# Rebalancing set-up and attention work across engines and DMA queues: loads, mask bias, value-tile fills, head selection and FFN weight rescaling

A Trainium2 kernel in raw Bass, reviewed for correctness before it was run.

## The reference

~~~python
import numpy as np
import jax
import jax.numpy as jnp
def _softmax(x, axis=-1):
    return jax.nn.softmax(x, axis=axis)
def _gelu(x):
    return jax.nn.gelu(x, approximate=True)
def _silu(x):
    return jax.nn.silu(x)
def _sigmoid(x):
    return jax.nn.sigmoid(x)
def _layernorm(x, axis=-1, eps=1e-05):
    m = jnp.mean(x, axis=axis, keepdims=True)
    v = jnp.var(x, axis=axis, keepdims=True)
    return (x - m) / jnp.sqrt(v + eps)
def _scatter_add(tgt, idx, src, axis=0):
    return tgt.at[idx].add(src)
def _segment_sum(src, seg, n):
    return jax.ops.segment_sum(src, seg, n)
kernel_name = 'mk_xattn_ffn_d1_seqx_r4_e3fbae'
def setup_inputs(seed: int=0):
    np.random.seed(seed)
    _w = jnp.asarray
    def _rec_inputs():
        import jax
        import jax.numpy as jnp
        _rk = jax.random.key(seed)
        x = -1.394e-06 + 0.9999 * jax.random.normal(jax.random.fold_in(_rk, 1), (8, 100, 256), jnp.float32)
        _lenS = 100 - jax.random.randint(jax.random.fold_in(_rk, 7), (8,), 0, max(1, 100 // 4) + 1, jnp.int32)
        _lenS2 = 361 - jax.random.randint(jax.random.fold_in(_rk, 8), (8,), 0, max(1, 361 // 4) + 1, jnp.int32)
        _ctx_1024P = jax.random.normal(jax.random.fold_in(_rk, 11), (8, 16, 256), jnp.float32)
        _ctx_1024c = jax.random.dirichlet(jax.random.fold_in(_rk, 511), 0.3 * jnp.ones((16,), jnp.float32), (8, 361))
        _ctx_1024t = jnp.einsum('bsk,bkd->bsd', _ctx_1024c, _ctx_1024P)
        _ctx_1024t = _ctx_1024t * jax.lax.rsqrt(jnp.mean(jnp.square(_ctx_1024t)) + 1e-12) * 0.953939
        ctx_1024 = 7.22013e-05 + 1.00017 * (_ctx_1024t + 0.3 * jax.random.normal(jax.random.fold_in(_rk, 611), (8, 361, 256), jnp.float32))
        _validS = jnp.arange(100)[None, :] < _lenS[:, None]
        _validS2 = jnp.arange(361)[None, :] < _lenS2[:, None]
        _causal = jnp.tril(jnp.ones((100, 100), dtype=bool))
        mask_Bx1x1xS2_bk0 = jnp.logical_not(jnp.broadcast_to(_validS2[:, None, None, :], (8, 1, 1, 361)))
        return (x, ctx_1024, mask_Bx1x1xS2_bk0)
    x, ctx_1024, mask_Bx1x1xS2_bk0 = _rec_inputs()
    def _L0_xattn_setup():
        import math
        import jax, jax.numpy as jnp
        import numpy as np
        NUM_BUCKETS = 32
        MAX_DISTANCE = 128
        H = 16
        D_MODEL = 256
        D_K = D_MODEL // H
        def _relative_position_bucket(relative_position):
            nb = NUM_BUCKETS // 2
            buckets = (relative_position > 0).astype(jnp.int32) * nb
            rp = jnp.abs(relative_position)
            max_exact = nb // 2
            is_small = rp < max_exact
            rp_large = max_exact + (jnp.log(jnp.maximum(rp, 1).astype(jnp.float32) / max_exact) / math.log(MAX_DISTANCE / max_exact) * (nb - max_exact)).astype(jnp.int32)
            rp_large = jnp.minimum(rp_large, nb - 1)
            return buckets + jnp.where(is_small, rp, rp_large)
        key = jax.random.key(seed)
        ks = jax.random.split(key, 8)
        B, T_k, T_q = (4, 512, 256)
        std = D_MODEL ** (-0.5)
        inp = {'src': jax.random.normal(ks[0], (B, T_k, D_MODEL), dtype=jnp.float32), 'dst': jax.random.normal(ks[1], (B, T_q, D_MODEL), dtype=jnp.float32), 'mask': jax.random.randint(ks[2], (B, 1, 1, T_k), 0, 2).astype(bool), 'Wq': jax.random.normal(ks[3], (D_MODEL, D_MODEL), dtype=jnp.float32) * std, 'Wk': jax.random.normal(ks[4], (D_MODEL, D_MODEL), dtype=jnp.float32) * std, 'Wv': jax.random.normal(ks[5], (D_MODEL, D_MODEL), dtype=jnp.float32) * std, 'Wo': jax.random.normal(ks[6], (D_MODEL, D_MODEL), dtype=jnp.float32) * std, 'rel_bias': jax.random.normal(ks[7], (H, NUM_BUCKETS), dtype=jnp.float32) * NUM_BUCKETS ** (-0.5)}
        return inp
    _L0_xattn_all = _L0_xattn_setup()
    _L0_xattn_in = {k: v for k, v in _L0_xattn_all.items() if k in ('Wq', 'Wk', 'Wv', 'Wo', 'rel_bias')}
    del _L0_xattn_all
    def _L0_ffn_setup():
        import jax, jax.numpy as jnp
        import numpy as np
        BLOCK = 32
        W_BITS = 4
        ACT_BITS = 16
        def act_qdq(x):
            qmax = 2.0 ** (ACT_BITS - 1) - 1.0
            scale = jnp.maximum(jnp.max(jnp.abs(x)) / qmax, 1e-12)
            return jnp.clip(jnp.round(x / scale), -qmax - 1.0, qmax) * scale
        def fixed_qdq_u16(x):
            scale = 1.0 / 65536.0
            return jnp.clip(jnp.round(x / scale), 0.0, 65535.0) * scale
        def lpbq_dequant(w):
            O, I = w.shape
            qmax = 2.0 ** (W_BITS - 1) - 1.0
            wb = w.reshape(O, I // BLOCK, BLOCK)
            s = jnp.maximum(jnp.max(jnp.abs(wb), axis=-1, keepdims=True) / qmax, 1e-12)
            wq = jnp.clip(jnp.round(wb / s), -qmax - 1.0, qmax) * s
            return wq.reshape(O, I)
        key = jax.random.key(seed)
        k1, k2, k3, k4 = jax.random.split(key, 4)
        B, S, H, I = (2, 1024, 256, 768)
        x = jax.random.normal(k1, (B, S, H), jnp.float32)
        w_gate = jax.random.normal(k2, (I, H), jnp.float32) * 0.02
        w_up = jax.random.normal(k3, (I, H), jnp.float32) * 0.02
        w_down = jax.random.normal(k4, (H, I), jnp.float32) * 0.02
        return {'x': x, 'w_gate': w_gate, 'w_up': w_up, 'w_down': w_down}
    _L0_ffn_all = _L0_ffn_setup()
    _L0_ffn_in = {k: v for k, v in _L0_ffn_all.items() if k in ('w_gate', 'w_up', 'w_down')}
    del _L0_ffn_all
    return {'x': x, 'ctx_1024': ctx_1024, 'mask_Bx1x1xS2_bk0': mask_Bx1x1xS2_bk0, 'L0_xattn_Wq': _L0_xattn_in['Wq'], 'L0_xattn_Wk': _L0_xattn_in['Wk'], 'L0_xattn_Wv': _L0_xattn_in['Wv'], 'L0_xattn_Wo': _L0_xattn_in['Wo'], 'L0_xattn_rel_bias': _L0_xattn_in['rel_bias'], 'L0_ffn_w_gate': _L0_ffn_in['w_gate'], 'L0_ffn_w_up': _L0_ffn_in['w_up'], 'L0_ffn_w_down': _L0_ffn_in['w_down']}
def reference(x, ctx_1024, mask_Bx1x1xS2_bk0, L0_xattn_Wq, L0_xattn_Wk, L0_xattn_Wv, L0_xattn_Wo, L0_xattn_rel_bias, L0_ffn_w_gate, L0_ffn_w_up, L0_ffn_w_down):
    import jax
    import jax.numpy as jnp
    def _L0_xattn_ref(src, dst, mask, Wq, Wk, Wv, Wo, rel_bias):
        import math
        import jax, jax.numpy as jnp
        import numpy as np
        NUM_BUCKETS = 32
        MAX_DISTANCE = 128
        H = 16
        D_MODEL = 256
        D_K = D_MODEL // H
        def _relative_position_bucket(relative_position):
            nb = NUM_BUCKETS // 2
            buckets = (relative_position > 0).astype(jnp.int32) * nb
            rp = jnp.abs(relative_position)
            max_exact = nb // 2
            is_small = rp < max_exact
            rp_large = max_exact + (jnp.log(jnp.maximum(rp, 1).astype(jnp.float32) / max_exact) / math.log(MAX_DISTANCE / max_exact) * (nb - max_exact)).astype(jnp.int32)
            rp_large = jnp.minimum(rp_large, nb - 1)
            return buckets + jnp.where(is_small, rp, rp_large)
        B, T_k, _ = src.shape
        T_q = dst.shape[1]
        q = (dst @ Wq.T).reshape(B, T_q, H, D_K)
        k = (src @ Wk.T).reshape(B, T_k, H, D_K)
        v = (src @ Wv.T).reshape(B, T_k, H, D_K)
        scores = jnp.einsum('bqhd,bkhd->bhqk', q, k)
        rel_pos = jnp.arange(T_k)[None, :] - jnp.arange(T_q)[:, None]
        rp_bucket = _relative_position_bucket(rel_pos)
        bias = rel_bias[:, rp_bucket]
        scores = scores + bias[None]
        scores = jnp.where(mask, scores, -1000000000.0)
        attn = jax.nn.softmax(scores, axis=-1)
        out = jnp.einsum('bhqk,bkhd->bqhd', attn, v).reshape(B, T_q, H * D_K)
        return out @ Wo.T
    def _L0_ffn_ref(x, w_gate, w_up, w_down):
        import jax, jax.numpy as jnp
        import numpy as np
        BLOCK = 32
        W_BITS = 4
        ACT_BITS = 16
        def act_qdq(x):
            qmax = 2.0 ** (ACT_BITS - 1) - 1.0
            scale = jnp.maximum(jnp.max(jnp.abs(x)) / qmax, 1e-12)
            return jnp.clip(jnp.round(x / scale), -qmax - 1.0, qmax) * scale
        def fixed_qdq_u16(x):
            scale = 1.0 / 65536.0
            return jnp.clip(jnp.round(x / scale), 0.0, 65535.0) * scale
        def lpbq_dequant(w):
            O, I = w.shape
            qmax = 2.0 ** (W_BITS - 1) - 1.0
            wb = w.reshape(O, I // BLOCK, BLOCK)
            s = jnp.maximum(jnp.max(jnp.abs(wb), axis=-1, keepdims=True) / qmax, 1e-12)
            wq = jnp.clip(jnp.round(wb / s), -qmax - 1.0, qmax) * s
            return wq.reshape(O, I)
        x = act_qdq(x)
        up = act_qdq(x @ lpbq_dequant(w_up).T)
        gate = act_qdq(x @ lpbq_dequant(w_gate).T)
        sig = fixed_qdq_u16(jax.nn.sigmoid(gate))
        gate = act_qdq(gate * sig)
        o = act_qdq(gate * up)
        return o @ lpbq_dequant(w_down).T
    x = x + _L0_xattn_ref(ctx_1024, _layernorm(x, axis=-1), mask_Bx1x1xS2_bk0, L0_xattn_Wq, L0_xattn_Wk, L0_xattn_Wv, L0_xattn_Wo, L0_xattn_rel_bias)
    x = x + _L0_ffn_ref(_layernorm(x, axis=-1), L0_ffn_w_gate, L0_ffn_w_up, L0_ffn_w_down)
    return x
_drawn_inputs = setup_inputs
def setup_inputs(seed=0):
    import zlib
    import numpy as np
    out = dict(_drawn_inputs(seed))
    spreads = {}
    factors = {}
    for name, (base, spread) in spreads.items():
        noise = np.random.default_rng([zlib.crc32(name.encode()), seed]).standard_normal(out[name].shape)
        drawn = base * np.exp(spread * noise) if base else spread * noise
        out[name] = jnp.asarray(drawn.astype(out[name].dtype))
    for name, factor in factors.items():
        out[name] = (out[name] * factor).astype(out[name].dtype)
    return out
~~~

## The kernel before

This version passed the check below.

Parts that the change does not touch are left out, as marked.

~~~python
from contextlib import ExitStack
import numpy as np
import concourse.bass as bass
from concourse import mybir
ALU = mybir.AluOpType
ACT = mybir.ActivationFunctionType
AX = mybir.AxisListType
F32 = mybir.dt.float32
F32R = mybir.dt.float32r
BF16 = mybir.dt.bfloat16
I16 = mybir.dt.int16
U16 = mybir.dt.uint16
U8 = mybir.dt.uint8
RMAX = bass.bass_isa.ReduceOp.max
P = 128
B, TQ, TK, DM = 8, 100, 361, 256
H, DK = 16, 16
GH = 4
NG = H // GH
NI = B * NG
NH = NI * GH
KC = DM // P
NT = 3
KT = (TK + NT - 1) // NT
TKE = TK + TK % 2
TKP = NT * KT
CW = TKP + TKP % 2
CSLOTS = 3
HW = 4 * DK
PW = 2 * (HW + DK)
NTOK = B * TQ
HALF = NTOK // 2
FF = 768
FC = FF // P
WBLK = 32
NBLK = FC * DM // WBLK
NREL = TQ + TK - 1
NBUCKET = 32
MASKED = float(2.0 ** 100)
LN_EPS = 1e-5
PRODUCTS = [(0, 0), (0, 1), (1, 0)]
ACT_QMAX = 32767.0
W_QMAX = 7.0
MIN_SCALE = 1e-12
UBITS = 65536.0
ROUND = 1.5 * 2.0 ** 23
FAR_FROM = [8, 12, 16, 23, 32, 46, 64, 91]
def bucket_of(rel):
    dist = abs(rel)
    bucket = dist if dist < 8 else 7 + sum(dist >= d for d in FAR_FROM)
    return bucket + (NBUCKET // 2 if rel > 0 else 0)
def build(nc, x, ctxT, mask, wqT, wkT, wvT, woT, relT, w_gate, w_up, w_down, onehot, hmask, ident, out):
    rel_row = nc.dram_tensor("rel_row", [H, NREL], F32, kind="Internal")
    with ExitStack() as ctx:
        def sb(name, shape, dt=F32):
            return ctx.enter_context(nc.sbuf_tensor(name, shape, dt))
        def sem(name):
            return ctx.enter_context(nc.semaphore(name))
        bank = [ctx.enter_context(nc.psum_tensor(f"bank{n}", [P, 512], F32)) for n in range(8)]
# ... lines 60 to 121 left out
        x_int = region_w[:, 0:KC * NTOK // 2].bitcast(I16).rearrange("p (c n) -> p c n", c=KC)
        loaded = {n: sem(f"loaded_{n}") for n in ("x", "wq", "wk", "wv", "wo", "const", "mask", "ffw")}
        ctx_loaded = [sem(f"ctx_loaded{b}") for b in range(B)]
        relrow_stored, bias_loaded, out_stored = sem("relrow_stored"), sem("bias_loaded"), sem("out_stored")
        dve_step, pool_step = sem("dve_step"), sem("pool_step")
        ln_var, ln_rstd, ln_mean = sem("ln_var"), sem("ln_rstd"), sem("ln_mean")
        xn_even, xn_odd = sem("xn_even"), sem("xn_odd")
        winv_done, wdiv_done, wround_done, ffw_done = sem("winv_done"), sem("wdiv_done"), sem("wround_done"), sem("ffw_done")
        fill_done, mask_done = sem("fill_done"), sem("mask_done")
        pad_done = sem("pad_done")
        wkv_high, wkv_low, ctx_high, ctx_low = sem("wkv_high"), sem("wkv_low"), sem("ctx_high"), sem("ctx_low")
        job_done, act_evac, dve_evac = sem("job_done"), sem("act_evac"), sem("dve_evac")
        qm_high, qm_low, bias_ready, v_ready = sem("qm_high"), sem("qm_low"), sem("bias_ready"), sem("v_ready")
        scores_ready, z_done, prob_ready, t_ready = sem("scores_ready"), sem("z_done"), sem("prob_ready"), sem("t_ready")
        pt_ready = sem("pt_ready")
        o_ready, rsum_done, attn_done = sem("o_ready"), sem("rsum_done"), sem("attn_done")
        wo_made, res_done = sem("wo_made"), sem("res_done")
        w_turned, w_high, w_low = sem("w_turned"), sem("w_high"), sem("w_low")
        x_turned, xint_act, xint_dve = sem("x_turned"), sem("xint_act"), sem("xint_dve")
        x_high, x_low = sem("x_high"), sem("x_low")
        amax_ready, gmax_ready, scale_ready = sem("amax_ready"), sem("gmax_ready"), sem("scale_ready")
        gu_made, gu_copied = sem("gu_made"), sem("gu_copied")
        gint_done = sem("gint_done")
        sig_done, sint_done, h_done = sem("sig_done"), sem("sint_done"), sem("h_done")
        uint_done, hint_done, o_done = sem("uint_done"), sem("hint_done"), sem("o_done")
        oint_done, o_high, o_low = sem("oint_done"), sem("o_high"), sem("o_low")
        down_made, y_done = sem("down_made"), sem("y_done")
        XT_BEFORE = 6
        def of_batch(b):
            return [("k", b, m) for m in range(KC)] + [("v", b, t) for t in range(NT)]
        jobs = []
        for b in range(B):
            if b == XT_BEFORE:
                jobs += [("xT", c, 0) for c in range(B // 2)]
            jobs += of_batch(b)
            if b == 0:
                jobs += [("rel", 0, 0)]
        jobs += [("q", g, hf) for hf in range(2) for g in range(NG)]
        def on_dve(n):
# ... lines 161 to 168 left out
        first_job, last_job = {}, {}
        for n, (kind, _, _) in enumerate(jobs):
            first_job.setdefault(kind, n)
            last_job[kind] = n
        def batch_done(b):
            return jobs.index(("v", b, NT - 1)) + 1
        WGROUPS = 9
        W_GATE, W_UP = 3, 6
        GROUPS = 4 * FC
# ... lines 178 to 181 left out
        FILLS = 7
        TOKENS_AFTER = 4
        SCALES_AFTER, ROUND_AFTER = (1, 2, 3), (5, 6, 7)
        block = ctx.enter_context(nc.Block())
        @block.sync
        def _(sp):
            sp.dma_start(wk_sb, wkT.rearrange("(c p) m -> p c m", p=P)).then_inc(loaded["wk"], 16)
            for b in range(B):
                sp.dma_start(ctxT_sb[:, b], ctxT[:, b]).then_inc(ctx_loaded[b], 16)
                if b == 0:
                    sp.dma_start(onehot_sb[:], onehot).then_inc(loaded["const"], 16)
                    sp.dma_start(rel_sb[:], relT).then_inc(loaded["const"], 16)
            sp.wait_ge(act_evac, first_job["rel"] + 1)
            sp.dma_start(rel_row.ap(), relrow_sb[:]).then_inc(relrow_stored, 16)
            sp.wait_ge(relrow_stored, 16)
            sp.wait_ge(mask_done, 1)
            window = bass.AP(rel_row, 0, [[1, TQ], [NREL, H], [1, TK]])
            sp.dma_start(bias_sb[:], window).then_inc(bias_loaded, 16)
            for c in range(B // 2):
                sp.wait_ge(y_done, 2 * c + 2)
                sp.dma_start(out[:, 2 * c:2 * c + 2, :], x_sb[:, 2 * c:2 * c + 2, :]).then_inc(out_stored, 16)
            sp.wait_ge(out_stored, 16 * (B // 2))
        def turned(c):
            return bank[c][:, 0:4 * TQ].rearrange("p (k n) -> p k n", k=KC)
        def of_tokens(t, c):
            return t[:, :, 2 * c * TQ:2 * (c + 1) * TQ]
        @block.gpsimd
        def _(pool):
            steps = [0]
            def link(ins):
                steps[0] += 1
                ins.then_inc(pool_step, 1)
                pool.wait_ge(pool_step, steps[0])
            pool.dma_start(mask_u8, mask.rearrange("b n -> (b n)").partition_broadcast(TQ)).then_inc(loaded["mask"], 16)
            nc.gpsimd.memset(mhalf[:], -0.5).then_inc(fill_done, 1)
            nc.gpsimd.memset(kst[:, :, TK:].bitcast(F32), 0.0).then_inc(fill_done, 1)
            nc.gpsimd.memset(amax[:], 0.0).then_inc(fill_done, 1)
            def normalize_tokens(c, n):
                bs, b = slice(2 * c, 2 * c + 2), 2 * c + 1
                pool.wait_ge(ln_var, n)
                link(nc.gpsimd.tensor_scalar(veps[:, bs], mv[:, bs, 1], LN_EPS, None, ALU.add))
                nc.gpsimd.tensor_tensor(rstd[:, bs], veps[:, bs], mhalf[:, bs], ALU.pow).then_inc(ln_rstd, 1)
                nc.gpsimd.tensor_scalar(negmean[:, b:b + 1], mv[:, b, 0:1], -1.0, None, ALU.mult).then_inc(ln_mean, 1)
                pool.wait_ge(ln_rstd, n)
                pool.wait_ge(ln_mean, n)
                nc.gpsimd.tensor_scalar(xn[:, b, :], x_sb[:, b, :], negmean[:, b:b + 1], rstd[:, b:b + 1],
                                        ALU.add, ALU.mult).then_inc(xn_odd, 1)
            def context_low(b):
                pool.wait_ge(ctx_high, b + 1)
                nc.gpsimd.tensor_tensor(csplit[:, b % CSLOTS, 1, :, 0:TKP], ctxT_sb[:, b],
                                        csplit[:, b % CSLOTS, 0, :, 0:TKP].bitcast(F32), ALU.subtract).then_inc(ctx_low, 1)
            for b in range(CSLOTS):
                context_low(b)
            pool.wait_ge(loaded["mask"], 16)
            nc.gpsimd.tensor_scalar(mask_add[:].rearrange("p b n -> p (b n)"), mask_u8, -1.0, MASKED,
                                    ALU.add, ALU.mult).then_inc(mask_done, 1)
            context_low(CSLOTS)
            normalize_tokens(0, 1)
            normalize_tokens(1, 2)
            context_low(CSLOTS + 1)
            normalize_tokens(2, 3)
            normalize_tokens(3, 4)
            def select_heads(g, i):
                pool.wait_ge(loaded["const"], 64)
                if not (isinstance(i, int) and i < 2):
                    pool.wait_ge(scores_ready, i * GH - GH)
                nc.gpsimd.tensor_tensor(
                    qm[:, g % 2, 0], qh[:, bass.ds(i, 1), :].bitcast(F32).to_broadcast([P, GH, TQ]),
                    hmask_sb[:].unsqueeze(2).to_broadcast([P, GH, TQ]), ALU.mult).then_inc(qm_high, 1)
            def add_mask(b, g, i):
                for h in (0, GH // 2):
                    taken = i * GH - 2 * GH + h + GH // 2
                    if not isinstance(i, int):
                        taken = pool.to_reg(taken)
                    pool.wait_ge(mask_done, 1)
                    if not (isinstance(i, int) and i < 2):
                        pool.wait_ge(z_done, taken)
                    nc.gpsimd.tensor_tensor(
                        mbias[:, g % 2, h:h + GH // 2], bias_sb[:, g * GH + h:g * GH + h + GH // 2, :],
                        mask_add[:, bass.ds(b, 1), :].to_broadcast([TQ, GH // 2, TK]), ALU.add).then_inc(bias_ready, 1)
            def blocks(m):
                return ffw[:, m, :].rearrange("p (n k) -> p n k", k=WBLK)
            for m in range(3):
                context_low(CSLOTS + 2 + m)
                pool.wait_ge(winv_done, m + 1)
                nc.gpsimd.tensor_tensor(blocks(m), blocks(m), winv[:, m, :].unsqueeze(2).to_broadcast([P, NBLK, WBLK]),
                                        ALU.mult).then_inc(wdiv_done, 1)
            for m in range(3):
                pool.wait_ge(wround_done, m + 1)
                nc.gpsimd.tensor_tensor(blocks(m), blocks(m), wscale[:, m, :].unsqueeze(2).to_broadcast([P, NBLK, WBLK]),
                                        ALU.mult).then_inc(ffw_done, 1)
            pool.wait_ge(job_done, last_job["xT"] + 1)
            pairs = v_st[:].rearrange("p u t a w -> p (u t a) w")
            for at, n, value in ((0, 2 * DK, 0.0), (2 * DK, DK, 1.0), (3 * DK, HW, 0.0), (HW + 3 * DK, DK, 1.0)):
                nc.gpsimd.memset(pairs[:, :, at:at + n], value).then_inc(fill_done, 1)
            pool.wait_ge(ctx_high, B)
            pool.wait_ge(ctx_low, B)
            pool.wait_ge(bias_loaded, 16)
            for g in range(2):
                add_mask(0, g, g)
            pool.wait_ge(act_evac, last_job["q"] + 1)
            pool.wait_ge(dve_evac, dve_after(last_job["q"]))
            for g in range(NG):
                select_heads(g, g)
                if g >= 2:
                    add_mask(0, g, g)
            with nc.gpsimd.Fori(1, B) as b:
                for g in range(NG):
                    select_heads(g, b * NG + g)
                    add_mask(b, g, b * NG + g)
            for c in range(B // 2):
                normalize_tokens(c, B // 2 + c + 1)
            def over_partitions(n):
                pool.wait_ge(amax_ready, n + 1)
                nc.gpsimd.partition_all_reduce(gmax[:, n:n + 1], amax[:, n:n + 1], P, RMAX).then_inc(gmax_ready, 1)
            over_partitions(0)
            over_partitions(1)
            over_partitions(2)
            over_partitions(3)
            over_partitions(4)
        @block.tensor
        def _(pe):
            for n, (kind, a, c) in enumerate(jobs):
                bk = bank[n % 8]
                bank_free(pe, n)
                if kind == "rel":
                    pe.wait_ge(loaded["const"], 64)
                    mm = nc.tensor.matmul(bk[0:H, 0:NREL], rel_sb[:], onehot_sb[:], start=True, stop=True)
                elif kind == "xT":
                    pe.wait_ge(xn_even, a + 1)
                    pe.wait_ge(xn_odd, a + 1)
# ... lines 313 to 316 left out
                elif kind == "q":
                    if n == first_job["q"]:
                        pe.wait_ge(loaded["wq"], 16)
                        pe.wait_ge(act_evac, last_job["xT"] + 1)
                    for k in range(KC):
                        mm = nc.tensor.matmul(bk[:, 0:HALF], wq_sb[:, k, a, :], xT[:, k, c * HALF:(c + 1) * HALF],
                                              start=(k == 0), stop=(k == KC - 1))
                elif kind == "k":
# ... lines 325 to 328 left out
                    for ws, xs in PRODUCTS:
                        for k in range(KC):
                            mm = nc.tensor.matmul(bk[:, 0:TKE], wksplit[:, ws, k, c * P:(c + 1) * P],
                                                  csplit[:, a % CSLOTS, xs, k, 0:TKE], start=(k == 0 and (ws, xs) == PRODUCTS[0]),
                                                  stop=(k == KC - 1 and (ws, xs) == PRODUCTS[-1]))
                elif kind == "v":
                    for ws, xs in PRODUCTS:
                        for k in range(KC):
                            mm = nc.tensor.matmul(bk[0:KT, 0:DM], csplit[:, a % CSLOTS, xs, k, c * KT:(c + 1) * KT],
                                                  wvsplit[:, ws, k, :], start=(k == 0 and (ws, xs) == PRODUCTS[0]),
                                                  stop=(k == KC - 1 and (ws, xs) == PRODUCTS[-1]))
                mm.then_inc(job_done, 1)
            pe.wait_ge(act_evac, len(jobs))
            pe.wait_ge(dve_evac, dve_after(len(jobs) - 1))
            def scores(step2, j, m, i, first):
                bk = bank[j % 4]
                u = (j // GH) % 2
                if j % GH == 0:
                    pe.wait_ge(qm_high, i + 1)
                    pe.wait_ge(qm_low, i + 1)
                if not first:
                    pe.wait_ge(z_done, m - 3)
                for part_no in range(2):
                    mm = nc.tensor.matmul(bk[0:TQ, 0:TKE], qm[:, u, part_no, j % GH, :],
                                          kst[:, bass.ds(i, 1), :].rearrange("p a n -> p (a n)"),
                                          start=(part_no == 0), stop=(part_no == 1))
                mm.then_inc(scores_ready, 1)
            def weigh(p, j):
                i = p * 2 + j // GH
                u, pair, second = j // GH, j % GH // 2, j % 2
                o = bank[6 + u][pair * HW:(pair + 1) * HW, 0:TQ]
                pe.wait_ge(pt_ready, p * 8 + j + 1)
                if j % GH == 0:
                    pe.wait_ge(v_ready, i + 1)
                    if not (isinstance(i, int) and i < 2):
                        pe.wait_ge(attn_done, i - 1)
                for t in range(NT):
                    mm = nc.tensor.matmul(o, v_st[:, u, t, pair, second * HW:(second + 1) * HW],
                                          pT[:, j % 4, t * TQ:(t + 1) * TQ],
                                          start=(not second and t == 0), stop=(bool(second) and t == NT - 1))
                mm.then_inc(o_ready, 1)
            def two_steps(p, last):
                static = isinstance(p, int)
                for j in range(8):
                    if not (last and j + 3 >= 8):
                        m = p * 8 + (j + 3)
                        jj = (j + 3) % 8
# ... lines 376 to 378 left out
                    pe.wait_ge(prob_ready, n + 1)
                    if not (static and n < 2):
                        pe.wait_ge(pt_ready, n - 1)
                    for t in range(NT):
# ... lines 383 to 385 left out
                    if j > 0:
                        weigh(p, j - 1)
                    elif not (static and p == 0):
                        weigh(p - 1, 7)
            pe.wait_ge(fill_done, FILLS)
            pe.wait_ge(pad_done, 1)
            for m in range(3):
                scores(None, m, m, 0, True)
            two_steps(0, False)
            with nc.tensor.Fori(1, NI // 2 - 1) as p:
                two_steps(p, False)
            two_steps(NI // 2 - 1, True)
            weigh(NI // 2 - 1, 7)
            def turn_weights(r):
                m, c = r // 3, r % 3
                bk = bank[4 + r % 4]
                if r >= 4:
                    pe.wait_ge(w_low, r - 3)
                for j in range(4):
                    n = 4 * c + j
                    at = (n % FC) * DM + (n // FC) * P if m < 2 else (n % KC) * FF + (n // KC) * P
                    mm = nc.tensor.transpose(bk[:, j * P:(j + 1) * P], ffw[:, m, at:at + P], ident_sb[:])
                mm.then_inc(w_turned, 1)
            pe.wait_ge(ffw_done, 3)
            pe.wait_ge(pt_ready, NH)
            pe.wait_ge(z_done, NH)
            turn_weights(0)
            turn_weights(1)
            pe.wait_ge(loaded["wo"], 16)
            for c in range(B // 2):
                pe.wait_ge(attn_done, 2 * NG * (c + 1))
                for j in range(2):
                    for k in range(KC):
                        mm = nc.tensor.matmul(bank[c][0:TQ, j * DM:(j + 1) * DM], attnT[:, (2 * c + j) * KC + k, :],
                                              wo_sb[:, k, :], start=(k == 0), stop=(k == KC - 1))
                mm.then_inc(wo_made, 1)
            for r in range(2, 6):
# ... lines 423 to 451 left out
            def down(b, k, ws, xs):
                first, final = (k == 0 and (ws, xs) == PRODUCTS[0]), (k == FC - 1 and (ws, xs) == (0, 1))
                return nc.tensor.matmul(bank[b][0:TQ, 0:DM], oq[xs][:, k, b * TQ:(b + 1) * TQ],
                                        wT[:, 2, ws, k * DM:(k + 1) * DM], start=first, stop=final)
# ... lines 456 to 465 left out
            for b in range(B):
                down(b, FC - 1, 0, 0)
                down(b, FC - 1, 1, 0)
                down(b, FC - 1, 0, 1).then_inc(down_made, 1)
        @block.scalar
        def _(act):
            act.dma_start(wv_sb[:], wvT.rearrange("(c p) m -> p c m", p=P)).then_inc(loaded["wv"], 16)
            act.dma_start(ident_sb[:], ident).then_inc(loaded["const"], 16)
            act.dma_start(hmask_sb[:], hmask).then_inc(loaded["const"], 16)
            act.dma_start(x_sb[:], x).then_inc(loaded["x"], 16)
            act.dma_start(wq_sb, wqT.rearrange("(c p) g m -> p c g m", p=P)).then_inc(loaded["wq"], 16)
            act.dma_start(ffw[:, 0, :].rearrange("p (c i) -> p c i", c=FC),
                          w_gate.rearrange("(c p) i -> p c i", p=P)).then_inc(loaded["ffw"], 16)
            act.dma_start(ffw[:, 1, :].rearrange("p (c i) -> p c i", c=FC),
                          w_up.rearrange("(c p) i -> p c i", p=P)).then_inc(loaded["ffw"], 16)
            act.dma_start(ffw[:, 2, :].rearrange("p (c i) -> p c i", c=KC),
                          w_down.rearrange("(c p) i -> p c i", p=P)).then_inc(loaded["ffw"], 16)
            act.dma_start(wo_sb[:], woT.rearrange("(c p) m -> p c m", p=P)).then_inc(loaded["wo"], 16)
            def context_high(b):
                act.wait_ge(ctx_loaded[b], 16)
                nc.scalar.copy(csplit[:, b % CSLOTS, 0, :, 0:TKP], ctxT_sb[:, b]).then_inc(ctx_high, 1)
            act.wait_ge(loaded["wk"], 16)
            nc.scalar.copy(wksplit[:, 0], wk_sb).then_inc(wkv_high, 1)
            context_high(0)
            act.wait_ge(loaded["wv"], 16)
            nc.scalar.copy(wvsplit[:, 0], wv_sb[:]).then_inc(wkv_high, 1)
            for b in range(1, CSLOTS):
                context_high(b)
            for n, (kind, a, c) in enumerate(jobs):
                bk = bank[n % 8]
                act.wait_ge(job_done, n + 1)
                if kind == "rel":
                    ins = nc.scalar.copy(relrow_sb[:], bk[0:H, 0:NREL])
                elif kind == "xT":
                    ins = nc.scalar.copy(xT[:, :, 2 * a * TQ:2 * (a + 1) * TQ],
                                         bk[:, 0:4 * TQ].rearrange("p (k n) -> p k n", k=KC))
                elif kind == "q":
                    ins = nc.scalar.copy(
                        qh[:].rearrange("p (b g) q -> p b g q", g=NG)[:, c * B // 2:(c + 1) * B // 2, a, :],
                        bk[:, 0:HALF].rearrange("p (b q) -> p b q", q=TQ))
                elif kind == "k":
                    nc.scalar.copy(kst[0:64, a * NG + 2 * c, 0:TK], bk[0:64, 0:TK])
                    ins = nc.scalar.copy(kst[64:P, a * NG + 2 * c + 1, 0:TK], bk[64:P, 0:TK])
                else:
                    ins = nc.scalar.copy(v_sb[:, a * NG:(a + 1) * NG, c],
                                         bk[0:KT, 0:DM].rearrange("p (g h d) -> p g h d", g=NG, h=GH))
                ins.then_inc(act_evac, 1)
                if (kind, c) == ("v", NT - 1) and a + CSLOTS < B:
                    context_high(a + CSLOTS)
            def stage_values(i, u):
                if not (isinstance(i, int) and i < 2):
                    act.wait_ge(o_ready, i * GH - GH)
                nc.scalar.copy(v_st[:, u].rearrange("p t a (c w) -> p (t a) c w", c=2)[:, :, :, 0:DK],
                               v_sb[:, bass.ds(i, 1)].rearrange("p i t (a c) d -> p (i t a) c d", c=2)).then_inc(v_ready, 1)
            def exponent(p, j, m):
                act.wait_ge(z_done, m + 1)
                nc.scalar.activation(prob[:, j % 4, 0:TK], prob[:, j % 4, 0:TK], ACT.Exp, bias=nmax[:, j % 4:j % 4 + 1],
                                     scale=-1.0).then_inc(prob_ready, 1)
            def two_steps(p, last):
                for j in range(8):
                    n = p * 8 + j
                    if not (last and j == 7):
                        exponent(p, (j + 1) % 8, n + 1)
                    act.wait_ge(t_ready, n + 1)
                    if not (isinstance(n, int) and n < 4):
                        act.wait_ge(o_ready, n - 3)
                    nc.scalar.copy(pT[:, j % 4, :], bank[4 + j % 2][0:KT, 0:NT * TQ]).then_inc(pt_ready, 1)
                    if j == 1:
                        stage_values(p * 2 + 1, 1)
                    if j == 5 and not last:
                        stage_values(p * 2 + 2, 0)
            act.wait_ge(fill_done, FILLS)
            act.wait_ge(act_evac, len(jobs))
            stage_values(0, 0)
            exponent(0, 0, 0)
            two_steps(0, False)
            with nc.scalar.Fori(1, NI // 2 - 1) as p:
                two_steps(p, False)
            two_steps(NI // 2 - 1, True)
            def weights_high(r):
                act.wait_ge(w_turned, r + 1)
                nc.scalar.copy(wT[:, r // 3, 0, r % 3 * 512:(r % 3 + 1) * 512], bank[4 + r % 4][:]).then_inc(w_high, 1)
            for r in range(6):
                weights_high(r)
            act.wait_ge(scale_ready, 1)
            for c in range(B // 4):
                act.wait_ge(x_turned, c + 1)
                nc.scalar.activation(of_tokens(x_int, c), turned(c), ACT.Copy, scale=scl[:, 0, 2:3]).then_inc(xint_act, 1)
            for c in range(B // 2):
                if c < B // 4:
# ... lines 556 to 568 left out
            for fc in range(FC):
                act.wait_ge(gint_done, fc + 1)
                nc.scalar.activation(gate[:, fc, :], g_int[:, fc, :], ACT.Sigmoid, scale=scl[:, 1, 1:2]).then_inc(sig_done, 1)
                if fc < FC - 1:
                    copy_group(2 * FC + 2 + 2 * fc)
                act.wait_ge(sig_done, fc + 1)
                nc.scalar.activation(s_int[:, fc, :], gate[:, fc, :], ACT.Copy, scale=UBITS).then_inc(sint_done, 1)
                if fc < FC - 1:
                    copy_group(2 * FC + 3 + 2 * fc)
            act.wait_ge(scale_ready, 3)
            for fc in range(FC):
                nc.scalar.activation(u_int[:, fc, :], up[:, fc, :], ACT.Copy, scale=scl[:, 2, 3:4]).then_inc(uint_done, 1)
                if fc > 0:
                    act.wait_ge(scale_ready, 4)
                    nc.scalar.activation(g_int[:, fc, :], gate[:, fc, :], ACT.Copy, scale=scl[:, 3, 3:4]).then_inc(hint_done, 1)
        @block.vector
        def _(dve):
# ... lines 586 to 597 left out
            def normalize_tokens(c, n):
                dve.wait_ge(ln_rstd, n)
                nc.vector.tensor_scalar(xn[:, 2 * c, :], x_sb[:, 2 * c, :], mv[:, 2 * c, 0:1], rstd[:, 2 * c:2 * c + 1],
                                        ALU.subtract, ALU.mult).then_inc(xn_even, 1)
            def weight_scales(m):
                link(nc.vector.tensor_reduce(wmax[:, m, :], ffw[:, m, :].rearrange("p (n k) -> p n k", k=WBLK), AX.X, ALU.max,
# ... lines 604 to 606 left out
            def round_weights(m):
                dve.wait_ge(wdiv_done, m + 1)
                link(nc.vector.tensor_scalar(ffw[:, m, :], ffw[:, m, :], ROUND, -ROUND, ALU.add, ALU.add))
                nc.vector.tensor_scalar(ffw[:, m, :], ffw[:, m, :], W_QMAX, -W_QMAX - 1.0, ALU.min, ALU.max).then_inc(wround_done, 1)
            for m, (w, split) in enumerate(((wk_sb, wksplit), (wv_sb[:], wvsplit))):
                dve.wait_ge(wkv_high, m + 1)
                nc.vector.tensor_tensor(split[:, 1], w, split[:, 0].bitcast(F32), ALU.subtract).then_inc(wkv_low, 1)
            dve.wait_ge(loaded["x"], 16)
            for c in range(B // 2):
                variance(c)
            for n, (kind, a, c) in enumerate(jobs):
# ... lines 618 to 631 left out
                if (kind, c) == ("k", KC - 1):
# ... lines 633 to 635 left out
                    if a in SCALES_AFTER:
                        dve.wait_ge(loaded["ffw"], 48)
                        weight_scales(SCALES_AFTER.index(a))
                    if a in ROUND_AFTER:
                        round_weights(ROUND_AFTER.index(a))
            def mask_low(i, u):
                if not (isinstance(i, int) and i < 2):
                    dve.wait_ge(scores_ready, i * GH - GH)
                for h in range(GH):
                    ins = nc.vector.tensor_scalar(qm[:, u, 1, h, :], ql[:, bass.ds(i, 1), :].rearrange("p a n -> p (a n)").bitcast(F32),
                                                  hmask_sb[:, h:h + 1], None, ALU.mult)
                ins.then_inc(qm_low, 1)
            def biased(j, m, i):
                if j % 2 == 0:
                    dve.wait_ge(bias_ready, i * 2 + j % GH // 2 + 1)
                if not (isinstance(m, int) and m < 4):
                    dve.wait_ge(t_ready, m - 3)
                made = m + 1 if isinstance(m, int) else dve.to_reg(m + 1)
                dve.wait_ge(pad_done, 1)
                dve.wait_ge(scores_ready, made)
                nc.vector.tensor_tensor_reduce(
                    out=prob[:, j % 4, 0:TK], in0=bank[j % 4][0:TQ, 0:TK], in1=mbias[:, (j // GH) % 2, j % GH, :],
# ... lines 658 to 663 left out
            def normalize(i, u, s):
                o = bank[6 + u]
                dve.wait_ge(rsum_done, i + 1)
                for pair in range(2):
                    values, sums = pair * HW, pair * HW + 2 * DK
                    rows = (2 * u + pair) * 2 * DK
                    ins = nc.vector.tensor_tensor(
                        attnT[rows:rows + 2 * DK, bass.ds(s, 1), :].rearrange("p a n -> p (a n)"), o[values:values + 2 * DK, 0:TQ],
                        rsum[sums:sums + 2 * DK, u, :], ALU.mult)
                ins.then_inc(attn_done, 1)
            def two_steps(p, last):
                for j in range(8):
                    if not (last and j + 2 >= 8):
                        biased((j + 2) % 8, p * 8 + j + 2, p * 2 + (j + 2) // GH)
                    if j % GH == 1 and not last:
                        mask_low(p * 2 + 2 + j // GH, j // GH)
                    if j % GH >= 2 and not (isinstance(p, int) and p == 0 and j < GH):
                        if j % GH == 2:
                            invert_sums(p * 2 + j // GH - 1, 1 - j // GH)
                        else:
                            normalize(p * 2 + j // GH - 1, 1 - j // GH, p + j // GH - 1)
            dve.wait_ge(job_done, len(jobs))
            nc.vector.memset(prob[:, :, TK:], 0.0).then_inc(pad_done, 1)
            dve.wait_ge(dve_evac, dve_after(len(jobs) - 1))
            mask_low(0, 0)
            mask_low(1, 1)
            biased(0, 0, 0)
            biased(1, 1, 0)
            two_steps(0, False)
            with nc.vector.Fori(1, NI // 2 - 1) as p:
                two_steps(p, False)
# ... lines 695 to 709 left out
            for c in range(B // 2):
                dve.wait_ge(wo_made, c + 1)
                pair = x_sb[:, 2 * c:2 * c + 2, :]
                nc.vector.tensor_tensor(pair, bank[c][0:TQ, :].rearrange("p (j d) -> p j d", j=2), pair,
                                        ALU.add).then_inc(res_done, 1)
                dve.wait_ge(res_done, c + 1)
                variance(c)
# ... lines 717 to 739 left out
            for c in range(B // 4, B // 2):
                dve.wait_ge(x_turned, c + 1)
                nc.vector.tensor_scalar(of_tokens(x_int, c), turned(c), scl[:, 0, 2:3], None, ALU.mult).then_inc(xint_dve, 1)
            for c in range(B // 2):
                dve.wait_ge(x_high, c + 1)
# ... lines 745 to 761 left out
            for fc in range(FC):
                nc.vector.tensor_scalar(g_int[:, fc, :], gate[:, fc, :], scl[:, 1, 3:4], None, ALU.mult).then_inc(gint_done, 1)
            link(nc.vector.tensor_scalar(unit[:, 0:1], scl[:, 1, 1:2], 1.0 / UBITS, None, ALU.mult))
            largest_of_group(2 * FC)
            ins = largest_of_group(2 * FC + 1)
            for fc in range(FC + 1):
                if fc < FC:
                    dve.wait_ge(sint_done, fc + 1)
                    nc.vector.tensor_tensor(gate[:, fc, :], g_int[:, fc, :], s_int[:, fc, :], ALU.mult).then_inc(h_done, 1)
                if fc < FC - 1:
                    largest_of_group(2 * FC + 2 + 2 * fc)
# ... lines 773 to 783 left out
            for fc in range(FC + 1):
                if fc < FC:
                    dve.wait_ge(uint_done, fc + 1)
                    if fc > 0:
                        dve.wait_ge(hint_done, fc)
                    nc.vector.tensor_tensor(up[:, fc, :], g_int[:, fc, :], u_int[:, fc, :], ALU.mult).then_inc(o_done, 1)
                if fc > 0:
                    dve.wait_ge(o_done, fc)
# ... lines 792 to 796 left out
            for fc in range(FC):
                nc.vector.tensor_scalar(g_int[:, fc, :], up[:, fc, :], scl[:, 4, 3:4], None, ALU.mult).then_inc(oint_done, 1)
                dve.wait_ge(oint_done, fc + 1)
                nc.vector.tensor_copy(oq[0][:, fc, :], g_int[:, fc, :]).then_inc(o_high, 1)
                dve.wait_ge(o_high, fc + 1)
                nc.vector.tensor_tensor(oq[1][:, fc, :], g_int[:, fc, :], oq[0][:, fc, :].bitcast(F32), ALU.subtract).then_inc(o_low, 1)
            for b in range(B):
                dve.wait_ge(down_made, b + 1)
                nc.vector.scalar_tensor_tensor(out=x_sb[:, b, :], in0=bank[b][0:TQ, 0:DM], scalar=scl[0:TQ, 4, 1:2],
                                               in1=x_sb[:, b, :], op0=ALU.mult, op1=ALU.add).then_inc(y_done, 1)
def kernel(x, ctx_1024, mask_Bx1x1xS2_bk0, L0_xattn_Wq, L0_xattn_Wk, L0_xattn_Wv, L0_xattn_Wo, L0_xattn_rel_bias,
           L0_ffn_w_gate, L0_ffn_w_up, L0_ffn_w_down):
# ... lines 809 to 835 left out
    for name, a in layout.items():
        a = np.ascontiguousarray(a)
        arrays[f"in_{name}"] = a
        args.append(nc.dram_tensor(f"in_{name}", a.shape, mybir.dt.from_np(a.dtype), kind="ExternalInput").ap())
    out = nc.dram_tensor("out_y", (TQ, B, DM), F32, kind="ExternalOutput").ap()
# ... lines 841 to 844 left out
~~~

## The change

The change takes work off GpSimd and off the ScalarE instruction stream at the head of the kernel. The x, FFN, Wq and Wo loads move to the sync queue, placed between the context loads, with Wo after them. ScalarE now computes the additive mask and selects the last head of each query group, VectorE fills the constant columns of `v_st`, and GpSimd selects only three heads per group. Two of the three FFN weight rescalings move behind the attention loop, and TensorE waits for each weight separately when it transposes it.

~~~diff
--- before.py
+++ after.py
@@ -130,9 +130,9 @@
         fill_done, mask_done = sem("fill_done"), sem("mask_done")
         pad_done = sem("pad_done")
         wkv_high, wkv_low, ctx_high, ctx_low = sem("wkv_high"), sem("wkv_low"), sem("ctx_high"), sem("ctx_low")
         job_done, act_evac, dve_evac = sem("job_done"), sem("act_evac"), sem("dve_evac")
-        qm_high, qm_low, bias_ready, v_ready = sem("qm_high"), sem("qm_low"), sem("bias_ready"), sem("v_ready")
+        qm_high, qm_last, qm_low, bias_ready, v_ready = sem("qm_high"), sem("qm_last"), sem("qm_low"), sem("bias_ready"), sem("v_ready")
         scores_ready, z_done, prob_ready, t_ready = sem("scores_ready"), sem("z_done"), sem("prob_ready"), sem("t_ready")
         pt_ready = sem("pt_ready")
         o_ready, rsum_done, attn_done = sem("o_ready"), sem("rsum_done"), sem("attn_done")
         wo_made, res_done = sem("wo_made"), sem("res_done")
@@ -190,8 +190,17 @@
                 sp.dma_start(ctxT_sb[:, b], ctxT[:, b]).then_inc(ctx_loaded[b], 16)
                 if b == 0:
                     sp.dma_start(onehot_sb[:], onehot).then_inc(loaded["const"], 16)
                     sp.dma_start(rel_sb[:], relT).then_inc(loaded["const"], 16)
+                if b == 1:
+                    sp.dma_start(x_sb[:], x).then_inc(loaded["x"], 16)
+                if 2 <= b < 5:
+                    slabs = (FC, FC, KC)[b - 2]
+                    sp.dma_start(ffw[:, b - 2, :].rearrange("p (c i) -> p c i", c=slabs),
+                                 (w_gate, w_up, w_down)[b - 2].rearrange("(c p) i -> p c i", p=P)).then_inc(loaded["ffw"], 16)
+                if b == 5:
+                    sp.dma_start(wq_sb, wqT.rearrange("(c p) g m -> p c g m", p=P)).then_inc(loaded["wq"], 16)
+            sp.dma_start(wo_sb[:], woT.rearrange("(c p) m -> p c m", p=P)).then_inc(loaded["wo"], 16)
             sp.wait_ge(act_evac, first_job["rel"] + 1)
             sp.dma_start(rel_row.ap(), relrow_sb[:]).then_inc(relrow_stored, 16)
             sp.wait_ge(relrow_stored, 16)
             sp.wait_ge(mask_done, 1)
@@ -231,11 +240,8 @@
                 nc.gpsimd.tensor_tensor(csplit[:, b % CSLOTS, 1, :, 0:TKP], ctxT_sb[:, b],
                                         csplit[:, b % CSLOTS, 0, :, 0:TKP].bitcast(F32), ALU.subtract).then_inc(ctx_low, 1)
             for b in range(CSLOTS):
                 context_low(b)
-            pool.wait_ge(loaded["mask"], 16)
-            nc.gpsimd.tensor_scalar(mask_add[:].rearrange("p b n -> p (b n)"), mask_u8, -1.0, MASKED,
-                                    ALU.add, ALU.mult).then_inc(mask_done, 1)
             context_low(CSLOTS)
             normalize_tokens(0, 1)
             normalize_tokens(1, 2)
             context_low(CSLOTS + 1)
@@ -245,10 +251,10 @@
                 pool.wait_ge(loaded["const"], 64)
                 if not (isinstance(i, int) and i < 2):
                     pool.wait_ge(scores_ready, i * GH - GH)
                 nc.gpsimd.tensor_tensor(
-                    qm[:, g % 2, 0], qh[:, bass.ds(i, 1), :].bitcast(F32).to_broadcast([P, GH, TQ]),
-                    hmask_sb[:].unsqueeze(2).to_broadcast([P, GH, TQ]), ALU.mult).then_inc(qm_high, 1)
+                    qm[:, g % 2, 0, 0:GH - 1], qh[:, bass.ds(i, 1), :].bitcast(F32).to_broadcast([P, GH - 1, TQ]),
+                    hmask_sb[:, 0:GH - 1].unsqueeze(2).to_broadcast([P, GH - 1, TQ]), ALU.mult).then_inc(qm_high, 1)
             def add_mask(b, g, i):
                 for h in (0, GH // 2):
                     taken = i * GH - 2 * GH + h + GH // 2
                     if not isinstance(i, int):
@@ -265,31 +271,29 @@
                 context_low(CSLOTS + 2 + m)
                 pool.wait_ge(winv_done, m + 1)
                 nc.gpsimd.tensor_tensor(blocks(m), blocks(m), winv[:, m, :].unsqueeze(2).to_broadcast([P, NBLK, WBLK]),
                                         ALU.mult).then_inc(wdiv_done, 1)
-            for m in range(3):
+            def scale_weights(m):
                 pool.wait_ge(wround_done, m + 1)
                 nc.gpsimd.tensor_tensor(blocks(m), blocks(m), wscale[:, m, :].unsqueeze(2).to_broadcast([P, NBLK, WBLK]),
                                         ALU.mult).then_inc(ffw_done, 1)
-            pool.wait_ge(job_done, last_job["xT"] + 1)
-            pairs = v_st[:].rearrange("p u t a w -> p (u t a) w")
-            for at, n, value in ((0, 2 * DK, 0.0), (2 * DK, DK, 1.0), (3 * DK, HW, 0.0), (HW + 3 * DK, DK, 1.0)):
-                nc.gpsimd.memset(pairs[:, :, at:at + n], value).then_inc(fill_done, 1)
+            scale_weights(0)
             pool.wait_ge(ctx_high, B)
             pool.wait_ge(ctx_low, B)
             pool.wait_ge(bias_loaded, 16)
-            for g in range(2):
-                add_mask(0, g, g)
+            add_mask(0, 0, 0)
             pool.wait_ge(act_evac, last_job["q"] + 1)
             pool.wait_ge(dve_evac, dve_after(last_job["q"]))
             for g in range(NG):
                 select_heads(g, g)
-                if g >= 2:
+                if g >= 1:
                     add_mask(0, g, g)
             with nc.gpsimd.Fori(1, B) as b:
                 for g in range(NG):
                     select_heads(g, b * NG + g)
                     add_mask(b, g, b * NG + g)
+            scale_weights(1)
+            scale_weights(2)
             for c in range(B // 2):
                 normalize_tokens(c, B // 2 + c + 1)
             def over_partitions(n):
                 pool.wait_ge(amax_ready, n + 1)
@@ -345,8 +349,9 @@
                 u = (j // GH) % 2
                 if j % GH == 0:
                     pe.wait_ge(qm_high, i + 1)
                     pe.wait_ge(qm_low, i + 1)
+                    pe.wait_ge(qm_last, i + 1)
                 if not first:
                     pe.wait_ge(z_done, m - 3)
                 for part_no in range(2):
                     mm = nc.tensor.matmul(bk[0:TQ, 0:TKE], qm[:, u, part_no, j % GH, :],
@@ -398,16 +403,16 @@
             weigh(NI // 2 - 1, 7)
             def turn_weights(r):
                 m, c = r // 3, r % 3
                 bk = bank[4 + r % 4]
+                pe.wait_ge(ffw_done, m + 1)
                 if r >= 4:
                     pe.wait_ge(w_low, r - 3)
                 for j in range(4):
                     n = 4 * c + j
                     at = (n % FC) * DM + (n // FC) * P if m < 2 else (n % KC) * FF + (n // KC) * P
                     mm = nc.tensor.transpose(bk[:, j * P:(j + 1) * P], ffw[:, m, at:at + P], ident_sb[:])
                 mm.then_inc(w_turned, 1)
-            pe.wait_ge(ffw_done, 3)
             pe.wait_ge(pt_ready, NH)
             pe.wait_ge(z_done, NH)
             turn_weights(0)
             turn_weights(1)
@@ -471,17 +476,8 @@
         def _(act):
             act.dma_start(wv_sb[:], wvT.rearrange("(c p) m -> p c m", p=P)).then_inc(loaded["wv"], 16)
             act.dma_start(ident_sb[:], ident).then_inc(loaded["const"], 16)
             act.dma_start(hmask_sb[:], hmask).then_inc(loaded["const"], 16)
-            act.dma_start(x_sb[:], x).then_inc(loaded["x"], 16)
-            act.dma_start(wq_sb, wqT.rearrange("(c p) g m -> p c g m", p=P)).then_inc(loaded["wq"], 16)
-            act.dma_start(ffw[:, 0, :].rearrange("p (c i) -> p c i", c=FC),
-                          w_gate.rearrange("(c p) i -> p c i", p=P)).then_inc(loaded["ffw"], 16)
-            act.dma_start(ffw[:, 1, :].rearrange("p (c i) -> p c i", c=FC),
-                          w_up.rearrange("(c p) i -> p c i", p=P)).then_inc(loaded["ffw"], 16)
-            act.dma_start(ffw[:, 2, :].rearrange("p (c i) -> p c i", c=KC),
-                          w_down.rearrange("(c p) i -> p c i", p=P)).then_inc(loaded["ffw"], 16)
-            act.dma_start(wo_sb[:], woT.rearrange("(c p) m -> p c m", p=P)).then_inc(loaded["wo"], 16)
             def context_high(b):
                 act.wait_ge(ctx_loaded[b], 16)
                 nc.scalar.copy(csplit[:, b % CSLOTS, 0, :, 0:TKP], ctxT_sb[:, b]).then_inc(ctx_high, 1)
             act.wait_ge(loaded["wk"], 16)
@@ -509,15 +505,24 @@
                 else:
                     ins = nc.scalar.copy(v_sb[:, a * NG:(a + 1) * NG, c],
                                          bk[0:KT, 0:DM].rearrange("p (g h d) -> p g h d", g=NG, h=GH))
                 ins.then_inc(act_evac, 1)
+                if kind == "rel":
+                    act.wait_ge(loaded["mask"], 16)
+                    nc.scalar.activation(mask_add[:].rearrange("p b n -> p (b n)"), mask_u8, ACT.Copy, bias=-MASKED,
+                                         scale=MASKED).then_inc(mask_done, 1)
                 if (kind, c) == ("v", NT - 1) and a + CSLOTS < B:
                     context_high(a + CSLOTS)
             def stage_values(i, u):
                 if not (isinstance(i, int) and i < 2):
                     act.wait_ge(o_ready, i * GH - GH)
                 nc.scalar.copy(v_st[:, u].rearrange("p t a (c w) -> p (t a) c w", c=2)[:, :, :, 0:DK],
                                v_sb[:, bass.ds(i, 1)].rearrange("p i t (a c) d -> p (i t a) c d", c=2)).then_inc(v_ready, 1)
+            def select_last_head(i, u):
+                if not (isinstance(i, int) and i < 2):
+                    act.wait_ge(scores_ready, i * GH - GH)
+                nc.scalar.activation(qm[:, u, 0, GH - 1, :], qh[:, bass.ds(i, 1), :].rearrange("p a n -> p (a n)").bitcast(F32),
+                                     ACT.Copy, scale=hmask_sb[:, GH - 1:GH]).then_inc(qm_last, 1)
             def exponent(p, j, m):
                 act.wait_ge(z_done, m + 1)
                 nc.scalar.activation(prob[:, j % 4, 0:TK], prob[:, j % 4, 0:TK], ACT.Exp, bias=nmax[:, j % 4:j % 4 + 1],
                                      scale=-1.0).then_inc(prob_ready, 1)
@@ -533,10 +538,15 @@
                     if j == 1:
                         stage_values(p * 2 + 1, 1)
                     if j == 5 and not last:
                         stage_values(p * 2 + 2, 0)
+                    if j % GH == 3 and not last:
+                        select_last_head(p * 2 + 2 + j // GH, j // GH)
             act.wait_ge(fill_done, FILLS)
             act.wait_ge(act_evac, len(jobs))
+            act.wait_ge(loaded["const"], 64)
+            select_last_head(0, 0)
+            select_last_head(1, 1)
             stage_values(0, 0)
             exponent(0, 0, 0)
             two_steps(0, False)
             with nc.scalar.Fori(1, NI // 2 - 1) as p:
@@ -681,8 +691,12 @@
                         if j % GH == 2:
                             invert_sums(p * 2 + j // GH - 1, 1 - j // GH)
                         else:
                             normalize(p * 2 + j // GH - 1, 1 - j // GH, p + j // GH - 1)
+            dve.wait_ge(job_done, last_job["xT"] + 1)
+            pairs = v_st[:].rearrange("p u t a w -> p (u t a) w")
+            for at, n, value in ((0, 2 * DK, 0.0), (2 * DK, DK, 1.0), (3 * DK, HW, 0.0), (HW + 3 * DK, DK, 1.0)):
+                nc.vector.memset(pairs[:, :, at:at + n], value).then_inc(fill_done, 1)
             dve.wait_ge(job_done, len(jobs))
             nc.vector.memset(prob[:, :, TK:], 0.0).then_inc(pad_done, 1)
             dve.wait_ge(dve_evac, dve_after(len(jobs) - 1))
             mask_low(0, 0)
~~~

## The check

The check is the build for the chip, then a run in the instruction-level simulator with its race detector on. The run must end, and the outputs must be finite and agree with the reference within bounds. The ways it can end:

A. it passes
B. a data race: two accesses to the same memory (SBUF, PSUM or DRAM) that nothing orders, a PSUM bank conflict among them
C. a semaphore race: a wait that different increments can meet, or an increment or clear that is not ordered with a wait and can change what the wait sees
D. deadlock or hang: instructions wait on each other for ever, whether the build finds the cycle, the simulator stops, or the run times out
E. NaN or inf turns up in an output or on the way
F. wrong values: finite, but they differ from the reference by more than the check allows
G. a read of memory that was never written or still holds another tile's data, or an access out of bounds
H. the build refuses the kernel: no space, an operand or instruction that the hardware rules do not allow, or a check of the builder such as low-precision accumulation
I. the chip stops the program with an error

## The review, before the run

**`qm`, now with three writers.** GpSimd writes `qm[:, g % 2, 0, 0:GH - 1]`, ScalarE writes `qm[:, u, 0, GH - 1, :]` and VectorE writes part 1. The three areas are disjoint and together cover all four heads.
- Read after write: TensorE adds `pe.wait_ge(qm_last, i + 1)` beside the two older waits, before the first head of a step.
- Counts: two calls come before the loop. Trips p = 0..14 add two each, for i = 2p+2 and 2p+3. The total is 32 = NI, and the last trip adds none.
- Write after read: `act.wait_ge(scores_ready, i * GH - GH)` means every head of step i-2, the previous user of slot u, has been scored.

**Deadlock through `qm_last`.** TensorE needs step 2p+2 at its j = 5, where jj = 0.
- ScalarE produces it at the end of its j = 3. By then it needs `t_ready` 8p+4 (TensorE j = 3), `z_done` 8p+5 (scores issued at j = 1), `o_ready` 8p (j = 0) and `scores_ready` 8p+4 (j = 0). All precede j = 5.
- Step 2p+3 is needed at j = 1 of trip p+1. It is produced after ScalarE's j = 7, which needs nothing past TensorE's j = 7 of trip p. No cycle.

**First `qm` writes on ScalarE.** GpSimd waits for `dve_evac` here and ScalarE does not. However, ScalarE has passed `act.wait_ge(fill_done, FILLS)`, and four of those increments now come from VectorE after its whole job loop. It has also waited for all of `act_evac`, which covers its own `qh` writes, and for `loaded["const"]` at 64, which covers `hmask_sb`.

**`fill_done`.** Three GpSimd memsets plus four VectorE memsets make 7. The visible waits ask for all 7, so no subset can satisfy them. ScalarE's `stage_values(0, 0)` and TensorE's reads come after that wait.

**`v_st` storage.** The old wait on the last xT job suggests it shares bytes with `xn`. VectorE repeats that wait. TensorE had waited for `xn_odd` and `xn_even` before those jobs, so both `xn` writers are ordered too.

**Mask.** ScalarE reads `mask_u8` after `loaded["mask"]`. `mask_done` still gates the bias DMA (`sp.wait_ge(mask_done, 1)`) and each `add_mask`. The value `MASKED*u - MASKED` gives exactly 0 or -2^100, as before. An immediate bias on `ACT.Copy` is new in the visible code, but it fits the `scale * in + bias` form.

**Loads.** The moved DMAs have no semaphore wait before them on either queue, so their ordering is unchanged. `ffw` still reaches 48, and x, wq and wo reach 16 each. The slab counts (6, 6, 2) match the old rearrangements.

**FFN weights.** GpSimd rescales m = 1 and 2 after its loop. The `wround_done` waits depend only on the earlier job phase. `turn_weights` waits for `ffw_done` at m + 1, and GpSimd increments in m order. The Wo product follows only `ffw_done` at 1, and GpSimd rescales m = 1 and 2 ahead of its second `normalize_tokens` calls, so the second layernorm cannot block the rescaling.

**Earlier `add_mask(0, 0, 0)`.** GpSimd no longer waits for the xT jobs before writing `mbias`. The `ctx_high` and `ctx_low` waits at B remain and cover sharing with `ctxT_sb`. Issue order stays 0, 1, 2, 3, so `bias_ready` counts hold. For steps 0 and 1 `select_heads` skips its `scores_ready` wait, so selecting heads before step 1's `add_mask` adds no cycle.

**Numerics and shapes.** The broadcasts are [P, 3, TQ] on all operands. The ScalarE product of `qh` with `hmask_sb[:, GH - 1:GH]` takes the same operands as the old GpSimd product, so the values should match. The dynamic index reaches 2·14+3 = 31, inside 32.

**Least trusted.** The allocations are not shown. `wscale` now lives through attention, and `mbias` slot 0 is written earlier. If either shares bytes with another live buffer, that is a race or, where waits order the accesses, wrong values. `wscale` is only 3·48 floats per partition, so a separate tensor is likely, and the visible waits fit `mbias` sharing only with `ctxT_sb`.

Chances: A 83%, B 6%, C 2%, D 3%, E 0.5%, F 2%, G 1%, H 2%, I 0.5%.

Forecast: A

## The result

The version passed the check.

## Which parts matter

Each of these was run through the same check:

- the change without its part at lines 409 to 513 (from `pe.wait_ge(ffw_done, 3)`) of the kernel before: failed with a data race ("RaceCondition: Single-core race (core 0) / WRITE(x_sb) without proper synchronization with prior op WRITE(x_sb) that updates loaded_x to 16, but this WRITE only waited on loaded_x >= 0. Both are SDMA packets (numbered per (queue, engine) ring, over the whole run, in the order their producers registered them): prior is packets on HWDGE queue of Activation (qActDynamicHW) engines 0,1,2,3,4,5,6,7,8,9 (#3 on engine 0); current is packets on HWDGE queue of SP (qSPDynamicHW) engines 0,1,2,3,4,5,6,7,8,9 (#5 on engine 0): different DMA queues, and nothing but a ")
- the change without its part at lines 520 to 685 (from `def exponent(p, j, m):`) of the kernel before: deadlocked ("DeadlockException: Deadlock detected! / simulate(): machine quiescent with 8 timeline(s) still parked — deadlock: /   core 0 I-1634: parked on SemWait { wait: SyncWait { sync_type: semaphore, id: 130, ant_name: Some("fill_done"), wait_mode: sem_ge_imm, wait_value: Some(7), wait_reg: None }, receive_overhead_ns: 4 }")

## Why

The check passed with the race detector on. Two runs with a part left out decide two places; the rest is read from the lines, except as noted at the end.

**Loads.** x, the three FFN weights, Wq and Wo left the ScalarE queue and appear on the sync queue. The run that kept the ScalarE copies (the same part also holds the new ScalarE mask and the removal of `pe.wait_ge(ffw_done, 3)`) failed with "WRITE(x_sb) without proper synchronization with prior op WRITE(x_sb) that updates loaded_x to 16". The prior writer sat on the Activation queue and the current one on the SP queue.

So removing the old calls is as necessary as adding the new ones. The Trainium skill's page "DMA: Bandwidth & Descriptors" says that only a completion semaphore orders two DMAs. With one load each, the counts stay at 16 for x, wq and wo and 48 for `ffw`.

**Fills.** `FILLS = 7` is now three GpSimd memsets plus four VectorE memsets of `v_st`. In VectorE's code they follow the job loop and need only `dve.wait_ge(job_done, last_job["xT"] + 1)`. TensorE increments `job_done` before its own `pe.wait_ge(fill_done, FILLS)`, so there is no cycle.

The run without the part that holds these memsets parked on `fill_done` with wait value 7. TensorE and ScalarE both wait there after their job loops, and GpSimd alone can supply only three. The printed line does not say which engine it is.

That same part holds the `select_last_head` definition and calls. TensorE meets `fill_done` before `qm_last` in code order, so the run says nothing about `qm_last` by itself.

**`qm`.** GpSimd writes heads 0 to 2 of the high part and ScalarE writes head 3.
- TensorE waits for both, through `qm_high` and `pe.wait_ge(qm_last, i + 1)`. Without the second wait, nothing visible would order head 3 of step 0 before its matmul (not run).
- For reuse, `act.wait_ge(scores_ready, i * GH - GH)` is 4(i-1), exactly all heads through step i-2, the slot's previous user.
- ScalarE makes two calls before the trips and two in each of trips 0 to 14, 32 in all. Without `not last`, trip 15 would index steps 32 and 33 of 32 (not run).
- ScalarE reads `qh`, which it wrote itself. `act.wait_ge(act_evac, len(jobs))` orders that.

**Mask.** ScalarE writes `mask_add` after the rel job. `mask_done` still gates the bias DMA and every `add_mask`. For u of 0 or 1, `MASKED*u - MASKED` is -2^100 or 0, the same values as `(u - 1)*MASKED`.

**FFN weights.** `scale_weights(1)` and `scale_weights(2)` follow GpSimd's attention loop. TensorE replaces `pe.wait_ge(ffw_done, 3)` with `pe.wait_ge(ffw_done, m + 1)` inside `turn_weights`. GpSimd increments in the order 0, 1, 2, so the count identifies the weight. Reordering those calls would let a transpose read an unscaled weight (not run).

**Earlier bias.** `add_mask(0, 0, 0)` still precedes the q waits but no longer follows a wait on the xT jobs, and step 1's now follows `select_heads(1, 1)`. The order 0, 1, 2, 3 is kept, so `bias_ready` counts hold.

**Not settled.** The allocations are left out, so why the longer life of `wscale` and the earlier write of `mbias` are safe rests on the passing run. No run isolates `qm_last`, the mask move or the per-weight wait. Whether the change saves time is not shown.

## On a chip

No chip run is shown, so the gain in time and the behaviour under real DMA timing stay open. The Trainium skill's page "ScalarE: Activation LUTs" reports scale and bias applied as one fused multiply-add with a single rounding, measured on trn2; that step is exact for the two mask values. The ordering in the changed code rests on semaphores attached to the producing instructions and DMAs.

## The review in hindsight

The forecast was right. The deciding steps were the counts: three GpSimd memsets plus four VectorE memsets for `fill_done`, 32 increments for `qm_last`, and the trip-by-trip check that ScalarE produces `qm_last` before TensorE's j = 5. The `fill_done` count is the one a run confirms directly: without the part that holds the VectorE memsets, the kernel parked at wait value 7.

The step on the loads was right too. Its totals of 16 and 48 imply one load each, and the diff's removed lines show it. The run that kept the old ScalarE calls raced on `x_sb` across the two queues, which shows why their removal matters.

Naming the left-out allocations as the least trusted place was fair; no visible line could have closed that.

## What to carry to other kernels

When a load moves to another engine's queue, check that the old call is gone: two loads of one tile on different queues raced here even though both raise the same semaphore. When increments move between engines, recount the semaphore's total over all engines and place each producer in code order against its waiters; here the missing fills left a wait for 7 that never came true.
